# Startup reordering of a routed decoder kernel: split weight and activation loads, first query/key product moved ahead, context splits spread over the attention loop, deeper row ring

A Trainium2 kernel in raw Bass, reviewed for correctness before it was run.

## The reference

~~~python
import numpy as np
import jax
import jax.numpy as jnp
def _softmax(x, axis=-1):
    return jax.nn.softmax(x, axis=axis)
def _gelu(x):
    return jax.nn.gelu(x, approximate=True)
def _silu(x):
    return jax.nn.silu(x)
def _sigmoid(x):
    return jax.nn.sigmoid(x)
def _layernorm(x, axis=-1, eps=1e-05):
    m = jnp.mean(x, axis=axis, keepdims=True)
    v = jnp.var(x, axis=axis, keepdims=True)
    return (x - m) / jnp.sqrt(v + eps)
def _scatter_add(tgt, idx, src, axis=0):
    return tgt.at[idx].add(src)
def _segment_sum(src, seg, n):
    return jax.ops.segment_sum(src, seg, n)
kernel_name = 'mk_decoder_postln_d1_seqx_r8_3b9038'
def setup_inputs(seed: int=0):
    np.random.seed(seed)
    _w = jnp.asarray
    def _rec_inputs():
        import jax
        import jax.numpy as jnp
        _rk = jax.random.key(seed)
        x = -0.000125 + 0.9999 * jax.random.normal(jax.random.fold_in(_rk, 1), (4, 256, 256), jnp.float32)
        _lenS = 256 - jax.random.randint(jax.random.fold_in(_rk, 7), (4,), 0, max(1, 256 // 4) + 1, jnp.int32)
        _lenS2 = 256 - jax.random.randint(jax.random.fold_in(_rk, 8), (4,), 0, max(1, 256 // 4) + 1, jnp.int32)
        itok_BxS_13_99985 = jax.random.randint(jax.random.fold_in(_rk, 11), (4, 256), 13, 99986, jnp.int32)
        _ctx_2048P = jax.random.normal(jax.random.fold_in(_rk, 12), (4, 16, 256), jnp.float32)
        _ctx_2048c = jax.random.dirichlet(jax.random.fold_in(_rk, 512), 0.3 * jnp.ones((16,), jnp.float32), (4, 256))
        _ctx_2048t = jnp.einsum('bsk,bkd->bsd', _ctx_2048c, _ctx_2048P)
        _ctx_2048t = _ctx_2048t * jax.lax.rsqrt(jnp.mean(jnp.square(_ctx_2048t)) + 1e-12) * 0.953939
        ctx_2048 = 6.82029e-06 + 0.0200006 * (_ctx_2048t + 0.3 * jax.random.normal(jax.random.fold_in(_rk, 612), (4, 256, 256), jnp.float32))
        return (x, itok_BxS_13_99985, ctx_2048)
    x, itok_BxS_13_99985, ctx_2048 = _rec_inputs()
    def _L0_attn_setup():
        import jax, jax.numpy as jnp
        import numpy as np
        HIDDEN = 256
        NUM_HEADS = 16
        HEAD_DIM = HIDDEN // NUM_HEADS
        RANK = 64
        BATCH = 1
        SEQ = 256
        key = jax.random.key(seed)
        k1, k2, k3, k4, k5 = jax.random.split(key, 5)
        s_in = 0.02
        return {'hidden_states': jax.random.normal(k1, (BATCH, SEQ, HIDDEN), jnp.float32), 'Wq': jax.random.normal(k2, (RANK, HIDDEN), jnp.float32) * s_in, 'Wk': jax.random.normal(k3, (RANK, HIDDEN), jnp.float32) * s_in, 'Wv': jax.random.normal(k4, (HIDDEN, HIDDEN), jnp.float32) * s_in, 'Wo': jax.random.normal(k5, (HIDDEN, HIDDEN), jnp.float32) * s_in}
    _L0_attn_all = _L0_attn_setup()
    _L0_attn_in = {k: v for k, v in _L0_attn_all.items() if k in ('Wq', 'Wk', 'Wv', 'Wo')}
    del _L0_attn_all
    def _L0_xattn_setup():
        import jax, jax.numpy as jnp
        import numpy as np
        B, S, D = (4, 512, 256)
        E = 4
        F = 1024 // E
        VOCAB = 12500
        key = jax.random.key(seed)
        k1, k2, k3, k4, k5 = jax.random.split(key, 5)
        hidden_states = jax.random.normal(k1, (B, S, D), dtype=jnp.float32)
        token_ids = jax.random.randint(k2, (B, S), 0, VOCAB, dtype=jnp.int64)
        Wg = jax.random.normal(k3, (E, F, D), dtype=jnp.float32) * 0.02
        Wu = jax.random.normal(k4, (E, F, D), dtype=jnp.float32) * 0.02
        Wd = jax.random.normal(k5, (E, D, F), dtype=jnp.float32) * 0.02
        return {'hidden_states': hidden_states, 'token_ids': token_ids, 'Wg': Wg, 'Wu': Wu, 'Wd': Wd}
    _L0_xattn_all = _L0_xattn_setup()
    _L0_xattn_in = {k: v for k, v in _L0_xattn_all.items() if k in ()}
    del _L0_xattn_all
    def _L0_ffn_setup():
        import jax, jax.numpy as jnp
        import numpy as np
        D_MODEL = 256
        D_FF = 1024
        N_EXPERTS = 4
        B, S = (2, 256)
        key = jax.random.key(seed)
        ks = jax.random.split(key, 6)
        scale = 0.02
        return {'hidden_states': jax.random.normal(ks[0], (B, S, D_MODEL), dtype=jnp.float32), 'Wr': jax.random.normal(ks[1], (D_MODEL, N_EXPERTS), dtype=jnp.float32) * scale, 'br': jnp.zeros((N_EXPERTS,), dtype=jnp.float32), 'Wg': jax.random.normal(ks[2], (N_EXPERTS, D_MODEL, D_FF), dtype=jnp.float32) * scale, 'Wu': jax.random.normal(ks[3], (N_EXPERTS, D_MODEL, D_FF), dtype=jnp.float32) * scale, 'Wd': jax.random.normal(ks[4], (N_EXPERTS, D_FF, D_MODEL), dtype=jnp.float32) * scale}
    _L0_ffn_all = _L0_ffn_setup()
    _L0_ffn_in = {k: v for k, v in _L0_ffn_all.items() if k in ('Wr', 'br', 'Wg', 'Wu', 'Wd')}
    del _L0_ffn_all
    return {'x': x, 'itok_BxS_13_99985': itok_BxS_13_99985, 'ctx_2048': ctx_2048, 'L0_attn_Wq': _L0_attn_in['Wq'], 'L0_attn_Wk': _L0_attn_in['Wk'], 'L0_attn_Wv': _L0_attn_in['Wv'], 'L0_attn_Wo': _L0_attn_in['Wo'], 'L0_ffn_Wr': _L0_ffn_in['Wr'], 'L0_ffn_br': _L0_ffn_in['br'], 'L0_ffn_Wg': _L0_ffn_in['Wg'], 'L0_ffn_Wu': _L0_ffn_in['Wu'], 'L0_ffn_Wd': _L0_ffn_in['Wd']}
def reference(x, itok_BxS_13_99985, ctx_2048, L0_attn_Wq, L0_attn_Wk, L0_attn_Wv, L0_attn_Wo, L0_ffn_Wr, L0_ffn_br, L0_ffn_Wg, L0_ffn_Wu, L0_ffn_Wd):
    import jax
    import jax.numpy as jnp
    def _L0_attn_ref(hidden_states, Wq, Wk, Wv, Wo):
        import jax, jax.numpy as jnp
        import numpy as np
        HIDDEN = 256
        NUM_HEADS = 16
        HEAD_DIM = HIDDEN // NUM_HEADS
        RANK = 64
        BATCH = 1
        SEQ = 256
        b, s, _ = hidden_states.shape
        qf = hidden_states @ Wq.T
        kf = hidden_states @ Wk.T
        head_f = jnp.ones((NUM_HEADS, RANK), hidden_states.dtype)
        scores = jnp.einsum('hr,bir,bjr->bhij', head_f, qf, kf)
        attn = jax.nn.softmax(scores.astype(jnp.float32), axis=-1).astype(hidden_states.dtype)
        v = (hidden_states @ Wv.T).reshape(b, s, NUM_HEADS, HEAD_DIM).transpose(0, 2, 1, 3)
        out = jnp.einsum('bhij,bhjd->bhid', attn, v)
        out = out.transpose(0, 2, 1, 3).reshape(b, s, HIDDEN)
        return out @ Wo.T
    def _L0_xattn_ref(hidden_states, token_ids, Wg, Wu, Wd):
        import jax, jax.numpy as jnp
        import numpy as np
        B, S, D = (4, 512, 256)
        E = 4
        F = 1024 // E
        VOCAB = 12500
        tokens_per_expert = VOCAB // E
        tid = jnp.clip(token_ids, 0, VOCAB - 1)
        expert_ids = jnp.minimum(tid // tokens_per_expert, E - 1)
        out = jnp.zeros_like(hidden_states)
        for e in range(E):
            g = jax.nn.silu(jnp.einsum('bsd,fd->bsf', hidden_states, Wg[e]))
            u = jnp.einsum('bsd,fd->bsf', hidden_states, Wu[e])
            y = jnp.einsum('bsf,df->bsd', g * u, Wd[e])
            out = jnp.where((expert_ids == e)[..., None], y, out)
        return out
    def _L0_ffn_ref(hidden_states, Wr, br, Wg, Wu, Wd):
        import jax, jax.numpy as jnp
        import numpy as np
        D_MODEL = 256
        D_FF = 1024
        N_EXPERTS = 4
        B, S = (2, 256)
        b, s, d = hidden_states.shape
        x = hidden_states.reshape(-1, d)
        logits = x @ Wr + br
        probs = jax.nn.softmax(logits, axis=-1)
        top_w, top_idx = jax.lax.top_k(probs, 1)
        g = jnp.einsum('td,edf->tef', x, Wg)
        u = jnp.einsum('td,edf->tef', x, Wu)
        h = jax.nn.silu(g) * u
        y = jnp.einsum('tef,efd->ted', h, Wd)
        sel = jnp.take_along_axis(y, top_idx[:, :, None], axis=1)[:, 0]
        out = sel * top_w
        return out.reshape(b, s, d)
    x = _layernorm(x + _L0_attn_ref(x, L0_attn_Wq, L0_attn_Wk, L0_attn_Wv, L0_attn_Wo), axis=-1)
    x = _layernorm(x + _L0_xattn_ref(x, itok_BxS_13_99985, ctx_2048, ctx_2048, ctx_2048), axis=-1)
    x = _layernorm(x + _L0_ffn_ref(x, L0_ffn_Wr, L0_ffn_br, L0_ffn_Wg, L0_ffn_Wu, L0_ffn_Wd), axis=-1)
    return x
_drawn_inputs = setup_inputs
def setup_inputs(seed=0):
    import zlib
    import numpy as np
    out = dict(_drawn_inputs(seed))
    spreads = {'L0_ffn_br': (0.0, 0.8)}
    factors = {'L0_attn_Wq': 6.098,
     'L0_attn_Wk': 5.497,
     'L0_attn_Wv': 4.701,
     'L0_attn_Wo': 4.74,
     'L0_ffn_Wr': 5.688,
     'L0_ffn_Wg': 4.804,
     'L0_ffn_Wu': 4.728,
     'L0_ffn_Wd': 4.749}
    for name, (base, spread) in spreads.items():
        noise = np.random.default_rng([zlib.crc32(name.encode()), seed]).standard_normal(out[name].shape)
        drawn = base * np.exp(spread * noise) if base else spread * noise
        out[name] = jnp.asarray(drawn.astype(out[name].dtype))
    for name, factor in factors.items():
        out[name] = (out[name] * factor).astype(out[name].dtype)
    return out
~~~

## The kernel before

This version passed the check below.

Parts that the change does not touch are left out, as marked.

~~~python
from contextlib import ExitStack
import numpy as np
import concourse.bass as bass
from concourse import mybir
ALU = mybir.AluOpType
ACT = mybir.ActivationFunctionType
AX = mybir.AxisListType
F32 = mybir.dt.float32
F32R = mybir.dt.float32r
BF16 = mybir.dt.bfloat16
I32 = mybir.dt.int32
P = 128
D = 256
DK = D // P
BATCH, SEQ = 4, 256
TOKENS = BATCH * SEQ
CHUNKS = TOKENS // P
RANK = 64
E = 4
VOCAB = 12500
PER_EXPERT = VOCAB // E
F = 1024
NQ = 4
FQ = F // NQ
T = (TOKENS + E * (P - 1)) // P
EPS = 1e-5
FAR = float(1 << 20)
TOK, LOG, ROW = D, D + 1, 264
REGION = TOKENS
BLOCKS2 = (E - 1) * (REGION // P) + T
RING = 4
PIECE = 512
GU = DK * 2 * FQ
CHUNK = GU + (FQ // P) * D
SLOTS = 3
CTX_CHUNK = (E // 2) * DK * D
N_CTX = 2
def route_kernel(nc, aw, xT_in, x_in, ids_in, wr_in, br_in, ctx_in, wffn_in, out):
    scr1 = nc.dram_tensor("x1_sorted", (T * P, ROW), F32).ap()
    scr2 = nc.dram_tensor("x2_sorted", (BLOCKS2 * P, ROW), F32).ap()
    with ExitStack() as ctx:
        def sb(name, shape, dt=F32):
            return ctx.enter_context(nc.sbuf_tensor(name, shape, dt))
        def sem(name):
            return ctx.enter_context(nc.semaphore(name))
        w_hi = sb("w_hi", [P, 2 * E * CHUNK], F32R)
        w_lo = sb("w_lo", [P, 2 * E * CHUNK], F32R)
        xr = sb("xr", [P, T * 2 * D], F32R)
        hT = sb("hT", [P, 2, 2, FQ], F32R)
        stage = sb("stage", [P, SLOTS, CHUNK])
        arena = sb("arena", [P, 9984])
        rows = sb("rows", [P, T, ROW])
        ring = sb("ring", [P, RING, ROW])
        gate = sb("gate", [P, 2, FQ])
        hid = sb("hid", [P, 2, FQ])
        x2T = sb("x2T", [P, D])
        padrow = sb("padrow", [P, ROW])
        ident = sb("ident", [P, P])
        below = sb("below", [P, P], BF16)
        ones = sb("ones", [P, P], BF16)
        ids = sb("ids", [P, CHUNKS], I32)
        wr = sb("wr", [P, DK, E])
        br = sb("br", [1, E])
# ... lines 64 to 110 left out
        def carve(n):
            cut[0] += n
            return arena[:, cut[0] - n:cut[0]]
        xT = carve(DK * TOKENS).rearrange("p (k n) -> p k n", k=DK)
        xn = carve(CHUNKS * D).rearrange("p (c d) -> p c d", c=CHUNKS)
        awt = carve(DK * (2 * RANK + 2 * D))
        wqk = awt[:, 0:DK * 2 * RANK].rearrange("p (k n) -> p k n", k=DK)
        wv = awt[:, 256:256 + DK * D].rearrange("p (k n) -> p k n", k=DK)
        woT = awt[:, 768:768 + DK * D].rearrange("p (k n) -> p k n", k=DK)
        wvo = carve(DK * D).rearrange("p (k n) -> p k n", k=DK)
        zt = carve(2 * 2 * D).rearrange("p (b c d) -> p b c d", b=2, c=2)
        at = carve(2 * 2 * SEQ).rearrange("p (b i j) -> p b i j", b=2, i=2)
        aT = carve(2 * 2 * SEQ).rearrange("p (b j i) -> p b j i", b=2, j=2)
        qk = carve(2 * 2 * SEQ).rearrange("p (b w i) -> p b w i", b=2, w=2)[0:RANK]
        acc = arena[:, 0:T * D].rearrange("p (t d) -> p t d", t=T)
        ctx_hi, ctx_lo = xr[:, 0:E * DK * D], xr[:, E * DK * D:2 * E * DK * D]
        X1T = 2 * E * DK * D
        def x1T(t, part):
            o = X1T + (t % 2) * 2 * D + part * D
            return xr[:, o:o + D]
        def x2s(t, part):
            o = t * 2 * D + part * D
            return xr[:, o:o + D]
        bank = [ctx.enter_context(nc.psum_tensor(f"bank{i}", [P, 512], F32)) for i in range(8)]
        pQK, pZ, pS, pT, pO, pR1, pW = bank[0], bank[1], bank[2:4], bank[4], bank[5], bank[6], bank[7]
        pX, pG, pH, pY, pC, pL, pR = bank[0], bank[1], bank[2], bank[3], bank[4], bank[5], bank[6]
        fX = [bank[0], bank[7]]
        fA, fH, fY = [bank[1], bank[5]], [bank[2], bank[6]], [bank[3], bank[4]]
        d_aw, d_xT, d_x, d_ids, d_wr = (sem(n) for n in ("d_aw", "d_xT", "d_x", "d_ids", "d_wr"))
        d_init1, d_init2 = sem("d_init1"), sem("d_init2")
        d_chunk = [sem(f"d_chunk{i}") for i in range(SLOTS)]
        d_rows = [sem(f"d_rows{t}") for t in range(T)]
        d_scat = [sem(f"d_scat{i}") for i in range(RING)]
        consts = sem("consts")
        pad_ready = sem("pad_ready")
        wvo_done, wvo_copied = sem("wvo_done"), sem("wvo_copied")
        m1_ready, r1_done, route1 = sem("m1_ready"), sem("r1_done"), sem("route1")
        qk_done, z_done, s_done, t_done, o_done = (sem(n) for n in ("qk_done", "z_done", "s_done", "t_done", "o_done"))
        qk_copied, z_copied, exp_done, aT_copied = (sem(n) for n in ("qk_copied", "z_copied", "exp_done", "aT_copied"))
        negmax_ready, o_read = sem("negmax_ready"), sem("o_read")
        var_ready, rstd_ready, row_ready = sem("var_ready"), sem("rstd_ready"), sem("row_ready")
        split_hi, split_lo = sem("split_hi"), sem("split_lo")
        dve_step = sem("dve_step")
        x_done, xhi_done, xlo_done, g_done = (sem(n) for n in ("x_done", "xhi_done", "xlo_done", "g_done"))
        silu_done, h_done, ht_done, hhi_done, hlo_done = (
            sem(n) for n in ("silu_done", "h_done", "ht_done", "hhi_done", "hlo_done"))
        y_done, y_read = sem("y_done"), sem("y_read")
        x2_ready, c_done, c_copied = sem("x2_ready"), sem("c_done"), sem("c_copied")
        l_done, mask_ready, r_done, slot_ready = (sem(n) for n in ("l_done", "mask_ready", "r_done", "slot_ready"))
        n_done, tables = sem("n_done"), sem("tables")
        lexp_done, topw_ready = sem("lexp_done"), sem("topw_ready")
        out_ready = sem("out_ready")
        LN1, LN2, LN3 = 0, BATCH, BATCH + T
        def scat(n):
            return d_scat[n % RING], 16 * (n // RING + 1)
        def pieces(n):
            return CTX_CHUNK // PIECE if n < N_CTX else CHUNK // PIECE
# ... lines 168 to 177 left out
                    got.append((src, ctx_hi[:, o:o + PIECE], ctx_lo[:, o:o + PIECE]))
                else:
                    q, e = divmod(n - N_CTX, E)
                    o = ((q % 2) * E + e) * CHUNK + i * PIECE
                    got.append((src, w_hi[:, o:o + PIECE], w_lo[:, o:o + PIECE]))
            return got
        all_pieces = [(n, i) + p for n in range(N_CTX + NQ * E) for i, p in enumerate(piece_list(n))]
        CTX_PIECES = pieces_to(N_CTX)
        Q_PIECES = E * pieces(N_CTX)
        share = [0, 0, 1, 2, 1, 2, 1, 2, 1, 2, 0]
        assert sum(share) == Q_PIECES and len(share) == T
        def quarter_pieces(q, t):
            a = CTX_PIECES + q * Q_PIECES + sum(share[:t])
            return range(a, a + share[t])
        items = [(q, t) for q in range(NQ) for t in range(T)]
        block = ctx.enter_context(nc.Block())
        @block.sync
        def _(sp):
            sp.dma_start(awt, aw).then_inc(d_aw, 16)
            sp.dma_start(ids[:], ids_in).then_inc(d_ids, 16)
            sp.dma_start(xT, xT_in.rearrange("p (k n) -> p k n", k=DK)).then_inc(d_xT, 16)
            sp.dma_start(xn, x_in.rearrange("p (c d) -> p c d", c=CHUNKS)).then_inc(d_x, 16)
            def load_chunk(n):
                if n >= SLOTS:
                    sp.wait_ge(split_lo, pieces_to(n - SLOTS + 1))
                src = ctx_in[:, n * CTX_CHUNK:(n + 1) * CTX_CHUNK] if n < N_CTX else wffn_in[n - N_CTX]
                sp.dma_start(stage[:, n % SLOTS, 0:pieces(n) * PIECE], src).then_inc(d_chunk[n % SLOTS], 16)
            for n in range(N_CTX + 2):
                load_chunk(n)
            sp.dma_start(wr[:], wr_in.rearrange("p (k n) -> p k n", k=DK)).then_inc(d_wr, 16)
            sp.dma_start(br[:], br_in).then_inc(d_wr, 16)
            sp.wait_ge(pad_ready, 1)
            sp.dma_start(scr2.rearrange("(p r) c -> p r c", p=P),
                         padrow[:].unsqueeze(1).broadcast_to([P, BLOCKS2, ROW])).then_inc(d_init2, 16)
            load_chunk(N_CTX + 2)
            for n in range(CHUNKS):
                sp.wait_ge(*scat(n))
            for t in range(T):
                sp.dma_start(rows[:, t, :], scr1[t * P:(t + 1) * P, :]).then_inc(d_rows[t], 16)
            load_chunk(N_CTX + 3)
            for n in range(N_CTX + 4, N_CTX + 7):
                load_chunk(n)
            for n in range(CHUNKS, CHUNKS + T):
                sp.wait_ge(*scat(n))
            sp.wait_ge(tables, 2)
            for t in range(T):
                r = sp.value_load(row2[0:1, t:t + 1], min_val=0, max_val=(BLOCKS2 - 1) * P)
                sp.dma_start(rows[:, t, :], scr2[bass.ds(r, P), :]).then_inc(d_rows[t], 16)
            for n in range(N_CTX + 7, N_CTX + NQ * E):
                load_chunk(n)
            for n in range(CHUNKS + T, CHUNKS + 2 * T):
                sp.wait_ge(*scat(n))
        @block.gpsimd
        def _(pool):
# ... lines 232 to 235 left out
            g = nc.gpsimd
            const(g.memset(padrow[:], 0.0))
            const(g.memset(ident[:], 1.0))
            const(g.memset(below[:], 1.0))
# ... lines 240 to 248 left out
            const(g.iota(prio[:], pattern=[[-1, E]], base=E, channel_multiplier=0,
                         allow_small_or_imprecise_dtypes=True))
            const(g.iota(base2[:], pattern=[[REGION, E]], base=0, channel_multiplier=0,
                         allow_small_or_imprecise_dtypes=True))
            pool.wait_ge(consts, const.n)
            g.memset(padrow[:, TOK:TOK + 1], FAR).then_inc(pad_ready, 1)
            const(g.affine_select(out=ident[:], in_=ident[:], compare_op=ALU.is_equal, fill=0.0, base=0,
                                  pattern=[[-1, P]], channel_multiplier=1))
            const(g.affine_select(out=below[:], in_=below[:], compare_op=ALU.is_gt, fill=0.0, base=0,
                                  pattern=[[1, P]], channel_multiplier=-1))
            def split(k):
                _, _, src, hi, lo = all_pieces[k]
                pool.wait_ge(split_hi, k + 1)
                g.tensor_tensor(out=lo, in0=src, in1=hi.bitcast(F32), op=ALU.subtract).then_inc(split_lo, 1)
            def root(n, buf, width):
                pool.wait_ge(var_ready, n + 1)
                g.tensor_tensor(out=rstd[:, buf, 0:width], in0=mv[:, buf, 0:width, 1], in1=mhalf[:, 0:width],
                                op=ALU.pow).then_inc(rstd_ready, 1)
            for k in range(CTX_PIECES):
                split(k)
            pool.wait_ge(route1, 1)
            pool.wait_ge(d_init1, 16)
            done = CTX_PIECES
            for b in range(BATCH):
                root(LN1 + b, b % 2, 2)
                for i in range(2):
                    c = 2 * b + i
                    pool.wait_ge(row_ready, c + 1)
                    g.indirect_dma_start(out=scr1, out_offset=bass.IndirectOffsetOnAxis(ap=slot1[:, c:c + 1], axis=0),
                                         in_=ring[:, c % RING, :], in_offset=None, bounds_check=T * P - 1,
                                         oob_is_err=False).then_inc(d_scat[c % RING], 16)
                split(done)
                done += 1
            pool.wait_ge(d_init2, 16)
            for i in range(T + 4):
                if 1 <= i <= T:
                    root(LN2 + i - 1, (i - 1) % 2, 1)
                if 4 <= i:
                    t = i - 4
                    n = CHUNKS + t
                    pool.wait_ge(slot_ready, t + 1)
                    g.indirect_dma_start(out=scr2, out_offset=bass.IndirectOffsetOnAxis(ap=slot2[:, t:t + 1], axis=0),
                                         in_=ring[:, n % RING, :], in_offset=None, bounds_check=E * REGION - 1,
                                         oob_is_err=False).then_inc(d_scat[n % RING], 16)
                if done < CTX_PIECES + Q_PIECES:
                    split(done)
                    done += 1
            assert done == CTX_PIECES + Q_PIECES
            for q in range(NQ):
                for t in range(T):
                    if q < NQ - 1:
                        for k in quarter_pieces(q + 1, t):
                            split(k)
            for t in range(T):
                n = CHUNKS + T + t
                root(LN3 + t, t % 2, 1)
                pool.wait_ge(out_ready, t + 1)
                g.indirect_dma_start(out=out, out_offset=bass.IndirectOffsetOnAxis(ap=outidx[:, t:t + 1], axis=0),
                                     in_=ring[:, n % RING, 0:D], in_offset=None, bounds_check=TOKENS - 1,
                                     oob_is_err=False).then_inc(d_scat[n % RING], 16)
        @block.tensor
        def _(pe):
            mm, tr = nc.tensor.matmul, nc.tensor.transpose
            def split_mm(dst, xhi, xlo, whi, wlo, start, stop):
                mm(dst, xhi, whi, start=start, stop=False)
                mm(dst, xhi, wlo, start=False, stop=False)
                return mm(dst, xlo, whi, start=False, stop=stop)
            pe.wait_ge(d_aw, 16)
            for d in range(DK):
                for k in range(DK):
                    last = mm(pW[:, d * D:(d + 1) * D], wv[:, k, d * P:(d + 1) * P], woT[:, k, :],
                              start=k == 0, stop=k == DK - 1)
            last.then_inc(wvo_done, 1)
            pe.wait_ge(consts, 13)
            pe.wait_ge(m1_ready, CHUNKS)
            R1 = pR1[:, 0:CHUNKS * E]
            mm(R1, below[:], m1[:].rearrange("p c e -> p (c e)"), start=True, stop=False)
            mm(R1, ones[:], m1cum[:, 0:CHUNKS, :].rearrange("p c e -> p (c e)"), start=False, stop=True)
            mm(pR1[:, 64:64 + E], ones[:], m1cum[:, CHUNKS, :], start=True, stop=True).then_inc(r1_done, 1)
            def front(b):
                if b >= 1:
                    pe.wait_ge(qk_copied, 2 * b)
                for k in range(DK):
                    last = mm(pQK[:, 0:SEQ], wqk[:, k, :], xT[:, k, b * SEQ:(b + 1) * SEQ],
                              start=k == 0, stop=k == DK - 1)
                last.then_inc(qk_done, 1)
                pe.wait_ge(wvo_copied, 1)
                if b >= 1:
                    pe.wait_ge(z_copied, b)
                for i in range(2):
                    for k in range(DK):
                        o = b * SEQ + i * P
                        last = mm(pZ[:, i * D:(i + 1) * D], xT[:, k, o:o + P], wvo[:, k, :],
                                  start=k == 0, stop=k == DK - 1)
                last.then_inc(z_done, 1)
                pe.wait_ge(qk_copied, 2 * (b + 1))
                if b >= 2:
                    pe.wait_ge(exp_done, 2 * (b - 1))
                for i in range(2):
                    last = mm(pS[b % 2][:, i * SEQ:(i + 1) * SEQ], qk[:, b % 2, 0, i * P:(i + 1) * P],
                              qk[:, b % 2, 1, :], start=True, stop=True)
                last.then_inc(s_done, 1)
            def back(b):
                pe.wait_ge(exp_done, 2 * (b + 1))
                if b >= 1:
                    pe.wait_ge(aT_copied, b)
                for j in range(2):
                    for i in range(2):
                        last = tr(pT[:, j * SEQ + i * P:j * SEQ + (i + 1) * P],
                                  at[:, b % 2, i, j * P:(j + 1) * P], ident[:])
                last.then_inc(t_done, 1)
                pe.wait_ge(aT_copied, b + 1)
                pe.wait_ge(z_copied, b + 1)
                if b >= 1:
                    pe.wait_ge(o_read, 2 * b)
                for i in range(2):
                    for j in range(2):
                        last = mm(pO[:, i * D:(i + 1) * D], aT[:, b % 2, j, i * P:(i + 1) * P],
                                  zt[:, b % 2, j, :], start=j == 0, stop=j == 1)
                last.then_inc(o_done, 1)
            pe.wait_ge(d_xT, 16)
            front(0)
            for b in range(BATCH):
                if b + 1 < BATCH:
                    front(b + 1)
                back(b)
            def ctx_off(t):
                return pe.value_load(off1[0:1, t:t + 1], min_val=0, max_val=(E - 1) * DK * D)
            def tx(t):
                pe.wait_ge(d_rows[t], 16)
                if t >= 1:
                    pe.wait_ge(xlo_done, t)
                for k in range(DK):
                    last = tr(pX[:, k * P:(k + 1) * P], rows[:, t, k * P:(k + 1) * P], ident[:])
                last.then_inc(x_done, 1)
            def up(t):
                pe.wait_ge(xlo_done, t + 1)
                if t >= 1:
                    pe.wait_ge(h_done, t)
                off = ctx_off(t)
                for k in range(DK):
                    w = bass.ds(off + k * D, D)
                    last = split_mm(pG[:, 0:D], x1T(t, 0)[:, k * P:(k + 1) * P], x1T(t, 1)[:, k * P:(k + 1) * P],
                                    ctx_hi[:, w], ctx_lo[:, w], k == 0, k == DK - 1)
                last.then_inc(g_done, 1)
            def th(t):
                pe.wait_ge(h_done, t + 1)
                if t >= 1:
                    pe.wait_ge(hlo_done, t)
                for k in range(DK):
                    last = tr(pH[:, k * P:(k + 1) * P], hid[:, t % 2, k * P:(k + 1) * P], ident[:])
                last.then_inc(ht_done, 1)
            def down(t):
                pe.wait_ge(hlo_done, t + 1)
# ... lines 403 to 405 left out
                for k in range(DK):
                    w = bass.ds(off + k * D, D)
                    last = split_mm(pY[:, 0:D], hT[:, t % 2, 0, k * P:(k + 1) * P], hT[:, t % 2, 1, k * P:(k + 1) * P],
                                    ctx_hi[:, w], ctx_lo[:, w], k == 0, k == DK - 1)
                last.then_inc(y_done, 1)
            def tc(t):
                pe.wait_ge(x2_ready, t + 1)
                if t >= 1:
                    pe.wait_ge(c_copied, t)
                for k in range(DK):
                    last = tr(pC[:, k * P:(k + 1) * P], ring[:, (CHUNKS + t) % RING, k * P:(k + 1) * P], ident[:])
                last.then_inc(c_done, 1)
            def logits(t):
                pe.wait_ge(c_copied, t + 1)
                if t >= 1:
                    pe.wait_ge(mask_ready, t)
                for k in range(DK):
                    mm(pL[:, 0:E], x2T[:, k * P:(k + 1) * P], wr[:, k, :], start=k == 0, stop=False)
                mm(pL[:, 0:E], one_row[:], br[:], start=False, stop=True).then_inc(l_done, 1)
            def rank(t):
                pe.wait_ge(mask_ready, t + 1)
                if t >= 1:
                    pe.wait_ge(slot_ready, t)
                mm(pR[:, 0:E], below[:], m2[:, t, :], start=True, stop=False)
                mm(pR[:, 0:E], ones[:], m2cum[:, t, :], start=False, stop=True).then_inc(r_done, 1)
            pe.wait_ge(split_lo, CTX_PIECES)
            pe.wait_ge(tables, 1)
            pe.wait_ge(d_wr, 32)
            tx(0)
            for i in range(T + 4):
# ... lines 436 to 439 left out
            pe.wait_ge(slot_ready, T)
            mm(pR[:, 0:E], ones[:], m2cum[:, T, :], start=True, stop=True).then_inc(n_done, 1)
            def ftx(t):
                pe.wait_ge(d_rows[t], 32)
                if t >= 2:
                    pe.wait_ge(xlo_done, T + t - 1)
                for k in range(DK):
                    last = tr(fX[t % 2][:, k * P:(k + 1) * P], rows[:, t, k * P:(k + 1) * P], ident[:])
                last.then_inc(x_done, 1)
            def w_off(t):
                return pe.value_load(off2[0:1, t:t + 1], min_val=0, max_val=(E - 1) * CHUNK)
            def fup(j):
                q, t = items[j]
                if t == 0:
                    pe.wait_ge(split_lo, CTX_PIECES + (q + 1) * Q_PIECES)
                if q == 0:
                    pe.wait_ge(xlo_done, T + t + 1)
# ... lines 457 to 459 left out
                for k in range(DK):
                    w = bass.ds(off + ((q % 2) * E * CHUNK + k * 2 * FQ), 2 * FQ)
                    last = split_mm(fA[j % 2][:, :], x2s(t, 0)[:, k * P:(k + 1) * P], x2s(t, 1)[:, k * P:(k + 1) * P],
                                    w_hi[:, w], w_lo[:, w], k == 0, k == DK - 1)
                last.then_inc(g_done, 1)
            def fth(j):
                pe.wait_ge(h_done, T + j + 1)
                if j >= 2:
                    pe.wait_ge(hlo_done, T + j - 1)
                for k in range(FQ // P):
                    last = tr(fH[j % 2][:, k * P:(k + 1) * P], hid[:, (T + j) % 2, k * P:(k + 1) * P], ident[:])
                last.then_inc(ht_done, 1)
            def fdown(j):
                q, t = items[j]
# ... lines 474 to 478 left out
                for k in range(FQ // P):
                    w = bass.ds(off + ((q % 2) * E * CHUNK + GU + k * D), D)
                    last = split_mm(fY[j % 2][:, 0:D], hT[:, b, 0, k * P:(k + 1) * P], hT[:, b, 1, k * P:(k + 1) * P],
                                    w_hi[:, w], w_lo[:, w], k == 0, k == FQ // P - 1)
                last.then_inc(y_done, 1)
            pe.wait_ge(tables, 2)
            ftx(0)
            ftx(1)
            for i in range(len(items) + 2):
                if i + 2 < T:
                    ftx(i + 2)
                if i < len(items):
                    fup(i)
                if 1 <= i <= len(items):
                    fth(i - 1)
                if i >= 2:
                    fdown(i - 2)
        @block.scalar
        def _(act):
            a = nc.scalar.activation
            act.wait_ge(pad_ready, 1)
            act.dma_start(scr1.rearrange("(p r) c -> p r c", p=P),
                          padrow[:].unsqueeze(1).broadcast_to([P, T, ROW])).then_inc(d_init1, 16)
            def front(b):
                act.wait_ge(qk_done, b + 1)
                if b >= 2:
                    act.wait_ge(s_done, b - 1)
                for w in range(2):
                    a(qk[:, b % 2, w, :], pQK[w * RANK:(w + 1) * RANK, 0:SEQ], ACT.Copy).then_inc(qk_copied, 1)
                act.wait_ge(z_done, b + 1)
                if b >= 2:
                    act.wait_ge(o_done, b - 1)
                a(zt[:, b % 2, :, :].rearrange("p c d -> p (c d)"), pZ[:, :], ACT.Copy).then_inc(z_copied, 1)
            def exps(b):
                act.wait_ge(negmax_ready, b + 1)
                if b >= 2:
                    act.wait_ge(t_done, b - 1)
                for i in range(2):
                    a(at[:, b % 2, i, :], pS[b % 2][:, i * SEQ:(i + 1) * SEQ], ACT.Exp, bias=negmax[:, b % 2, i:i + 1],
                      accum_out=esum[:, b % 2, i:i + 1]).then_inc(exp_done, 1)
            def split(k):
                n, _, src, hi, _ = all_pieces[k]
                act.wait_ge(d_chunk[n % SLOTS], 16 * (n // SLOTS + 1))
                if n >= chunk_of(2, 0):
                    act.wait_ge(y_done, T + ((n - N_CTX) // E - 1) * T)
                a(hi, src, ACT.Copy).then_inc(split_hi, 1)
            front(0)
            exps(0)
            for k in range(CTX_PIECES):
                split(k)
            done = CTX_PIECES
            for b in range(BATCH):
                if b + 1 < BATCH:
                    front(b + 1)
                    exps(b + 1)
                act.wait_ge(t_done, b + 1)
                if b >= 2:
                    act.wait_ge(o_done, b - 1)
                a(aT[:, b % 2, :, :].rearrange("p j i -> p (j i)"), pT[:, :], ACT.Copy).then_inc(aT_copied, 1)
                split(done)
                done += 1
            def xhi(t):
                act.wait_ge(x_done, t + 1)
                if t >= 2:
                    act.wait_ge(g_done, t - 1)
                a(x1T(t, 0), pX[:, 0:D], ACT.Copy).then_inc(xhi_done, 1)
            def silu(t):
                act.wait_ge(g_done, t + 1)
                if t >= 2:
                    act.wait_ge(h_done, t - 1)
                a(gate[:, t % 2, :], pG[:, 0:D], ACT.Silu).then_inc(silu_done, 1)
            def evac(t):
                act.wait_ge(c_done, t + 1)
                if t >= 1:
                    act.wait_ge(l_done, t)
                a(x2T[:], pC[:, 0:D], ACT.Copy).then_inc(c_copied, 1)
            def hhi(t):
                act.wait_ge(ht_done, t + 1)
                if t >= 2:
                    act.wait_ge(y_done, t - 1)
                a(hT[:, t % 2, 0, :], pH[:, 0:D], ACT.Copy).then_inc(hhi_done, 1)
            xhi(0)
            for i in range(T + 2):
                for stage_of, t in ((xhi, i + 1), (silu, i), (evac, i - 2), (hhi, i)):
                    if 0 <= t < T and not (stage_of is xhi and t == 0):
                        stage_of(t)
                if done < CTX_PIECES + Q_PIECES:
                    split(done)
                    done += 1
            def fxhi(t):
                act.wait_ge(x_done, T + t + 1)
                if t == 0:
                    act.wait_ge(y_done, T)
                a(x2s(t, 0), fX[t % 2][:, 0:D], ACT.Copy).then_inc(xhi_done, 1)
            def fsilu(j):
                act.wait_ge(g_done, T + j + 1)
                act.wait_ge(h_done, T + j - 1)
                a(gate[:, (T + j) % 2, :], fA[j % 2][:, 0:FQ], ACT.Silu).then_inc(silu_done, 1)
            def fhhi(j):
                act.wait_ge(ht_done, T + j + 1)
                act.wait_ge(y_done, T + j - 1)
                a(hT[:, (T + j) % 2, 0, :], fH[j % 2][:, 0:FQ], ACT.Copy).then_inc(hhi_done, 1)
            fxhi(0)
            fxhi(1)
            for i in range(len(items) + 1):
# ... lines 584 to 589 left out
                if i < len(items):
                    q, t = items[i]
                    if q + 1 < NQ:
                        for k in quarter_pieces(q + 1, t):
                            split(k)
                if i == 3 * T:
                    a(lexp[:], rows[:, :, LOG:LOG + E], ACT.Exp).then_inc(lexp_done, 1)
        @block.vector
        def _(dve):
# ... lines 599 to 604 left out
            def tile_tables(count_bank, col):
                step(v.tensor_tensor(out=gt[:], in0=count_bank[:, col:col + E].unsqueeze(2).broadcast_to([P, E, CHUNKS]),
                                     in1=fill[:], op=ALU.is_gt))
                step(v.tensor_reduce(out=ntile[:], in_=gt[:], axis=AX.X, op=ALU.add))
                for e in range(1, E):
                    step(v.tensor_tensor(out=first[:, e:e + 1], in0=first[:, e - 1:e], in1=ntile[:, e - 1:e], op=ALU.add))
                step(v.tensor_tensor(out=past[:], in0=tile_no[:].unsqueeze(2).broadcast_to([P, T, E]),
                                     in1=first[:].unsqueeze(1).broadcast_to([P, T, E]), op=ALU.is_ge))
                step(v.tensor_reduce(out=expert[:], in_=past[:, :, 1:E], axis=AX.X, op=ALU.add))
            step(v.memset(first[:], 0.0))
# ... lines 615 to 617 left out
            step(v.memset(ge1[:, 0, :], 1.0))
            dve.wait_ge(d_ids, 16)
            step(v.tensor_copy(idf[:], ids[:]))
            for e in range(1, E):
                step(v.tensor_scalar(out=ge1[:, e, :], in0=idf[:], scalar1=float(e * PER_EXPERT), scalar2=None,
# ... lines 623 to 637 left out
            step(v.tensor_tensor(out=pos1[:], in0=pR1[:, 0:CHUNKS * E].rearrange("p (c e) -> p c e", e=E),
                                 in1=first128[:].unsqueeze(1).broadcast_to([P, CHUNKS, E]), op=ALU.add))
            step(v.tensor_tensor(out=pos1[:], in0=pos1[:], in1=m1[:], op=ALU.mult))
            step(v.tensor_reduce(out=slot1f[:], in_=pos1[:], axis=AX.X, op=ALU.add))
            v.tensor_copy(slot1[:], slot1f[:]).then_inc(route1, 1)
            def maxes(b):
                dve.wait_ge(s_done, b + 1)
                step(v.reduce_max(negmax[:, b % 2, :], pS[b % 2][:, :].rearrange("p (i j) -> p i j", i=2), AX.X))
                v.tensor_scalar(out=negmax[:, b % 2, :], in0=negmax[:, b % 2, :], scalar1=-1.0, scalar2=None,
                                op0=ALU.mult).then_inc(negmax_ready, 1)
            def norm(n, buf, i, row, done):
                dve.wait_ge(rstd_ready, n + 1)
                v.tensor_scalar(out=row, in0=row, scalar1=mv[:, buf, i, 0:1], scalar2=rstd[:, buf, i:i + 1],
                                op0=ALU.subtract, op1=ALU.mult).then_inc(done, 1)
            def moments(buf, width, rowsof):
                for i in range(width):
# ... lines 654 to 658 left out
            maxes(0)
            dve.wait_ge(d_x, 16)
            for b in range(BATCH):
                if b + 1 < BATCH:
# ... lines 663 to 665 left out
                for i in range(2):
                    c = 2 * b + i
                    if c >= RING:
                        dve.wait_ge(*scat(c - RING))
                    v.tensor_copy(ring[:, c % RING, TOK:TOK + 1], tok[:, c:c + 1])
                    v.memset(ring[:, c % RING, LOG:ROW], 0.0)
                    v.scalar_tensor_tensor(out=ring[:, c % RING, 0:D], in0=pO[:, i * D:(i + 1) * D],
                                           scalar=rinv[:, b % 2, i:i + 1], in1=xn[:, c, :],
                                           op0=ALU.mult, op1=ALU.add).then_inc(o_read, 1)
                dve.wait_ge(o_read, 2 * (b + 1))
                moments(b % 2, 2, [ring[:, (2 * b + i) % RING, 0:D] for i in range(2)])
                for i in range(2):
                    norm(LN1 + b, b % 2, i, ring[:, (2 * b + i) % RING, 0:D], row_ready)
            def ring_of(t):
                return (CHUNKS + t) % RING
            def xlo(t):
                dve.wait_ge(xhi_done, t + 1)
# ... lines 683 to 696 left out
            def resid(t):
                dve.wait_ge(y_done, t + 1)
                dve.wait_ge(*scat(CHUNKS + t - RING))
                r = ring[:, ring_of(t), 0:D]
                ins = v.tensor_tensor(out=r, in0=pY[:, 0:D], in1=rows[:, t, 0:D], op=ALU.add)
# ... lines 702 to 741 left out
            step(v.tensor_scalar(out=off2[:], in0=expert[:], scalar1=float(CHUNK), scalar2=None, op0=ALU.mult))
            step(v.tensor_tensor(out=pastf[:], in0=past[:], in1=first[:].unsqueeze(1).broadcast_to([P, T, E]), op=ALU.mult))
            step(v.reduce_max(begun[:], pastf[:], AX.X))
            step(v.tensor_tensor(out=begun[:], in0=tile_no[:], in1=begun[:], op=ALU.subtract))
# ... lines 746 to 774 left out
            def finish(t):
                n = CHUNKS + T + t
                dve.wait_ge(*scat(n - RING))
                dve.wait_ge(y_read, T + 3 * T + t + 1)
                r = ring[:, n % RING, 0:D]
                step(v.scalar_tensor_tensor(out=r, in0=acc[:, t, :], scalar=topw[:, t:t + 1], in1=rows[:, t, 0:D],
                                            op0=ALU.mult, op1=ALU.add))
                moments(t % 2, 1, [r])
            def finish_norm(t):
                norm(LN3 + t, t % 2, 0, ring[:, (CHUNKS + T + t) % RING, 0:D], out_ready)
            fxlo(0)
            fxlo(1)
# ... lines 787 to 801 left out
def kernel(**inputs):
# ... lines 803 to 811 left out
    wg, wu, wd = (np.asarray(inputs[f"L0_ffn_W{c}"]) for c in "gud")
    aw = np.concatenate([rows_first(np.concatenate([wq, wk], 0).T, DK), rows_first(wv, DK), rows_first(wo.T, DK)], 1)
    ctxT = np.concatenate([rows_first(ctx[e].T, DK) for e in range(E)], 1)
    chunks = []
# ... lines 816 to 831 left out
    args = [nc.dram_tensor(n, a.shape, mybir.dt.from_np(a.dtype), kind="ExternalInput").ap() for n, a in arrays.items()]
    out = nc.dram_tensor("out_tokens", (TOKENS, D), F32, kind="ExternalOutput").ap()
# ... lines 834 to 837 left out
~~~

## The change

The edit shortens the start of the kernel. The attention weights and transposed activations arrive in two parts each, so the first query/key product can start on a small load while the rest is in flight. The four context pieces, formerly split into high and low parts before the attention loop, are now split one per batch inside it, and later pieces shift accordingly. The `scr1` fill moves to the sync queue, the ids load moves to the scalar queue, and the row ring grows from four to six slots so that normalisation waits less on scatters.

~~~diff
--- before.py
+++ after.py
@@ -25,11 +25,12 @@
 T = (TOKENS + E * (P - 1)) // P
 EPS = 1e-5
 FAR = float(1 << 20)
 TOK, LOG, ROW = D, D + 1, 264
+QKW = DK * 2 * RANK
 REGION = TOKENS
 BLOCKS2 = (E - 1) * (REGION // P) + T
-RING = 4
+RING = 6
 PIECE = 512
 GU = DK * 2 * FQ
 CHUNK = GU + (FQ // P) * D
 SLOTS = 3
@@ -135,9 +136,10 @@
         pQK, pZ, pS, pT, pO, pR1, pW = bank[0], bank[1], bank[2:4], bank[4], bank[5], bank[6], bank[7]
         pX, pG, pH, pY, pC, pL, pR = bank[0], bank[1], bank[2], bank[3], bank[4], bank[5], bank[6]
         fX = [bank[0], bank[7]]
         fA, fH, fY = [bank[1], bank[5]], [bank[2], bank[6]], [bank[3], bank[4]]
-        d_aw, d_xT, d_x, d_ids, d_wr = (sem(n) for n in ("d_aw", "d_xT", "d_x", "d_ids", "d_wr"))
+        d_aqk, d_avo, d_xT0, d_xT, d_x, d_ids, d_wr = (
+            sem(n) for n in ("d_aqk", "d_avo", "d_xT0", "d_xT", "d_x", "d_ids", "d_wr"))
         d_init1, d_init2 = sem("d_init1"), sem("d_init2")
         d_chunk = [sem(f"d_chunk{i}") for i in range(SLOTS)]
         d_rows = [sem(f"d_rows{t}") for t in range(T)]
         d_scat = [sem(f"d_scat{i}") for i in range(RING)]
@@ -192,11 +194,16 @@
         items = [(q, t) for q in range(NQ) for t in range(T)]
         block = ctx.enter_context(nc.Block())
         @block.sync
         def _(sp):
-            sp.dma_start(awt, aw).then_inc(d_aw, 16)
-            sp.dma_start(ids[:], ids_in).then_inc(d_ids, 16)
-            sp.dma_start(xT, xT_in.rearrange("p (k n) -> p k n", k=DK)).then_inc(d_xT, 16)
+            xT_rows = xT_in.rearrange("p (k n) -> p k n", k=DK)
+            sp.dma_start(awt[:, 0:QKW], aw[:, 0:QKW]).then_inc(d_aqk, 16)
+            sp.dma_start(xT[:, :, 0:SEQ], xT_rows[:, :, 0:SEQ]).then_inc(d_xT0, 16)
+            sp.dma_start(awt[:, QKW:], aw[:, QKW:]).then_inc(d_avo, 16)
+            sp.dma_start(xT[:, :, SEQ:], xT_rows[:, :, SEQ:]).then_inc(d_xT, 16)
+            sp.wait_ge(pad_ready, 1)
+            sp.dma_start(scr1.rearrange("(p r) c -> p r c", p=P),
+                         padrow[:].unsqueeze(1).broadcast_to([P, T, ROW])).then_inc(d_init1, 16)
             sp.dma_start(xn, x_in.rearrange("p (c d) -> p c d", c=CHUNKS)).then_inc(d_x, 16)
             def load_chunk(n):
                 if n >= SLOTS:
                     sp.wait_ge(split_lo, pieces_to(n - SLOTS + 1))
@@ -205,9 +212,8 @@
             for n in range(N_CTX + 2):
                 load_chunk(n)
             sp.dma_start(wr[:], wr_in.rearrange("p (k n) -> p k n", k=DK)).then_inc(d_wr, 16)
             sp.dma_start(br[:], br_in).then_inc(d_wr, 16)
-            sp.wait_ge(pad_ready, 1)
             sp.dma_start(scr2.rearrange("(p r) c -> p r c", p=P),
                          padrow[:].unsqueeze(1).broadcast_to([P, BLOCKS2, ROW])).then_inc(d_init2, 16)
             load_chunk(N_CTX + 2)
             for n in range(CHUNKS):
@@ -263,13 +269,11 @@
             def root(n, buf, width):
                 pool.wait_ge(var_ready, n + 1)
                 g.tensor_tensor(out=rstd[:, buf, 0:width], in0=mv[:, buf, 0:width, 1], in1=mhalf[:, 0:width],
                                 op=ALU.pow).then_inc(rstd_ready, 1)
-            for k in range(CTX_PIECES):
-                split(k)
             pool.wait_ge(route1, 1)
             pool.wait_ge(d_init1, 16)
-            done = CTX_PIECES
+            done = 0
             for b in range(BATCH):
                 root(LN1 + b, b % 2, 2)
                 for i in range(2):
                     c = 2 * b + i
@@ -312,9 +316,19 @@
             def split_mm(dst, xhi, xlo, whi, wlo, start, stop):
                 mm(dst, xhi, whi, start=start, stop=False)
                 mm(dst, xhi, wlo, start=False, stop=False)
                 return mm(dst, xlo, whi, start=False, stop=stop)
-            pe.wait_ge(d_aw, 16)
+            def qk_of(b):
+                if b >= 1:
+                    pe.wait_ge(qk_copied, 2 * b)
+                for k in range(DK):
+                    last = mm(pQK[:, 0:SEQ], wqk[:, k, :], xT[:, k, b * SEQ:(b + 1) * SEQ],
+                              start=k == 0, stop=k == DK - 1)
+                last.then_inc(qk_done, 1)
+            pe.wait_ge(d_aqk, 16)
+            pe.wait_ge(d_xT0, 16)
+            qk_of(0)
+            pe.wait_ge(d_avo, 16)
             for d in range(DK):
                 for k in range(DK):
                     last = mm(pW[:, d * D:(d + 1) * D], wv[:, k, d * P:(d + 1) * P], woT[:, k, :],
                               start=k == 0, stop=k == DK - 1)
@@ -326,13 +340,9 @@
             mm(R1, ones[:], m1cum[:, 0:CHUNKS, :].rearrange("p c e -> p (c e)"), start=False, stop=True)
             mm(pR1[:, 64:64 + E], ones[:], m1cum[:, CHUNKS, :], start=True, stop=True).then_inc(r1_done, 1)
             def front(b):
                 if b >= 1:
-                    pe.wait_ge(qk_copied, 2 * b)
-                for k in range(DK):
-                    last = mm(pQK[:, 0:SEQ], wqk[:, k, :], xT[:, k, b * SEQ:(b + 1) * SEQ],
-                              start=k == 0, stop=k == DK - 1)
-                last.then_inc(qk_done, 1)
+                    qk_of(b)
                 pe.wait_ge(wvo_copied, 1)
                 if b >= 1:
                     pe.wait_ge(z_copied, b)
                 for i in range(2):
@@ -365,10 +375,10 @@
                     for j in range(2):
                         last = mm(pO[:, i * D:(i + 1) * D], aT[:, b % 2, j, i * P:(i + 1) * P],
                                   zt[:, b % 2, j, :], start=j == 0, stop=j == 1)
                 last.then_inc(o_done, 1)
+            front(0)
             pe.wait_ge(d_xT, 16)
-            front(0)
             for b in range(BATCH):
                 if b + 1 < BATCH:
                     front(b + 1)
                 back(b)
@@ -495,11 +505,9 @@
                     fdown(i - 2)
         @block.scalar
         def _(act):
             a = nc.scalar.activation
-            act.wait_ge(pad_ready, 1)
-            act.dma_start(scr1.rearrange("(p r) c -> p r c", p=P),
-                          padrow[:].unsqueeze(1).broadcast_to([P, T, ROW])).then_inc(d_init1, 16)
+            act.dma_start(ids[:], ids_in).then_inc(d_ids, 16)
             def front(b):
                 act.wait_ge(qk_done, b + 1)
                 if b >= 2:
                     act.wait_ge(s_done, b - 1)
@@ -523,11 +531,9 @@
                     act.wait_ge(y_done, T + ((n - N_CTX) // E - 1) * T)
                 a(hi, src, ACT.Copy).then_inc(split_hi, 1)
             front(0)
             exps(0)
-            for k in range(CTX_PIECES):
-                split(k)
-            done = CTX_PIECES
+            done = 0
             for b in range(BATCH):
                 if b + 1 < BATCH:
                     front(b + 1)
                     exps(b + 1)
~~~

## The check

The check is the build for the chip, then a run in the instruction-level simulator with its race detector on. The run must end, and the outputs must be finite and agree with the reference within bounds. The ways it can end:

A. it passes
B. a data race: two accesses to the same memory (SBUF, PSUM or DRAM) that nothing orders, a PSUM bank conflict among them
C. a semaphore race: a wait that different increments can meet, or an increment or clear that is not ordered with a wait and can change what the wait sees
D. deadlock or hang: instructions wait on each other for ever, whether the build finds the cycle, the simulator stops, or the run times out
E. NaN or inf turns up in an output or on the way
F. wrong values: finite, but they differ from the reference by more than the check allows
G. a read of memory that was never written or still holds another tile's data, or an access out of bounds
H. the build refuses the kernel: no space, an operand or instruction that the hardware rules do not allow, or a check of the builder such as low-precision accumulation
I. the chip stops the program with an error

## The review, before the run

**Split counts.** `CTX_CHUNK` is 1024, so `CTX_PIECES` = 4. `CHUNK` is 1536, so `Q_PIECES` = 4·3 = 12 and the target is 16.
- Pool starts at `done = 0`, makes 4 splits in the batch loop and has T+4 = 15 later trips for the other 12. The assert holds.
- ScalarE makes 4, then has T+2 = 13 trips for 12. Both engines reach 16 before `quarter_pieces(1, t)`.
- TensorE's `pe.wait_ge(split_lo, CTX_PIECES)` before `tx(0)` is met inside the batch loop. ScalarE reaches `xhi(0)` only after its own four, so nothing circles there.

**Sync queue order.**
- `load_chunk(3)` waits for `split_lo` 2 and `load_chunk(4)` for 4. Pieces 0 to 3 use chunks 0 and 1, which are loaded without a wait.
- The `scr2` fill now sits behind Pool's second batch trip. Pool waits for `d_init2` only after all four, so there is no cycle.
- Chunk 5 needs 7 splits, which is Pool trip i=2. Pieces 13 to 15 read it at trips 9 to 11.
- Chunks 6, 7 and 8 need 10, 13 and 16, all reached by trip 11 without help from the sync queue.

**Late Pool splits (trips 8 to 11 are new).** Pool trip i's split needs ScalarE trip i. That trip runs `evac(i-2)`, which needs `root(LN2+i-2)` from Pool trip i-1. `resid(t)` with six slots waits for scatter 2+t; for t≥6 that is Pool trip t-2. All dependencies point backwards.

**Ring.**
- Each reuse waits on `scat(n - RING)`: chunks 6 and 7 on scatters 0 and 1, `resid(t)` on 2+t, `finish(t)` on 13+t.
- The next scatter on a `d_scat` semaphore follows VectorE's wait for the previous one, so the increments cannot mix.
- Eight chunks fill all six slots in phase one, so the pad columns from `v.memset(ring[:, c % RING, LOG:ROW], 0.0)` exist everywhere.
- 8 is not a multiple of 6, so a bare `t % RING` would break. Every visible use goes through `ring_of`, `(CHUNKS + t) % RING`, `(CHUNKS + T + t) % RING`, `n % RING`, `c % RING` or `(2 * b + i) % RING`.
- `mv` and `rstd` reuse does not lean on the dropped scatter waits, because `norm` waits for `rstd_ready`.

**Split loads.**
- `QKW` = 256 matches `wqk`'s columns. `wv` and `woT` start at 256 and 768, behind `d_avo`.
- `qk_of(0)` and `front(0)` read only columns 0 to 255 of each k, behind `d_xT0`. Batches 1 to 3 follow `pe.wait_ge(d_xT, 16)`.
- The two xT loads interleave (256–1023 and 1280–2047 against 0–255 and 1024–1279). They share no byte, though a detector that used bounding ranges would object.

**PSUM.** The early product uses bank 0, the weight product bank 7 and the routing counts bank 6. Bank 0 is rewritten only after `qk_copied`. Phase-two reuse of banks is ordered by the same waits as before.

**Fills and ids.** `scr1` is filled after `pad_ready`, and Pool still waits for `d_init1`. VectorE still waits for `d_ids`. No visible ScalarE operation needs the dropped `pad_ready` wait.

**Context operands.** ScalarE writes `ctx_hi`. Pool waits `split_hi` k+1, writes `ctx_lo` and raises `split_lo`, on which TensorE waits. They do not overlap the `x1T` columns.

**Space, the place that deserves least trust.** The visible SBUF tensors come to about 208,500 bytes per partition, 2,112 more than before. The Trainium skill's SBUF page gives about 208 KiB (212,992 bytes) usable. About 4,400 bytes remain for the hidden small tensors. Their uses suggest roughly 3,000 to 3,700 bytes with padding, which is tight but likely to fit.

**Numerics.** The arithmetic is unchanged.

Chances: A 86%, B 4%, C 1%, D 2%, E 0.5%, F 1%, G 1%, H 4%, I 0.5%.

Forecast: A

## The result

The version passed the check.

## An earlier try

An earlier version of this change failed with a semaphore race:

~~~text
SemaphoreRace: PE (I-590) waits for semaphore $100 d_aw >= 16, which can be met by SP (I-52) (incremented it to 16) and also by SP (I-54) (incremented it to 32): on hardware the wait may pass after either.
~~~

From that version to this one:

~~~diff
--- before.py
+++ after.py
@@ -131,19 +131,20 @@
             return xr[:, o:o + D]
         def x2s(t, part):
             o = t * 2 * D + part * D
             return xr[:, o:o + D]
         bank = [ctx.enter_context(nc.psum_tensor(f"bank{i}", [P, 512], F32)) for i in range(8)]
         pQK, pZ, pS, pT, pO, pR1, pW = bank[0], bank[1], bank[2:4], bank[4], bank[5], bank[6], bank[7]
         pX, pG, pH, pY, pC, pL, pR = bank[0], bank[1], bank[2], bank[3], bank[4], bank[5], bank[6]
         fX = [bank[0], bank[7]]
         fA, fH, fY = [bank[1], bank[5]], [bank[2], bank[6]], [bank[3], bank[4]]
-        d_aw, d_xT, d_x, d_ids, d_wr = (sem(n) for n in ("d_aw", "d_xT", "d_x", "d_ids", "d_wr"))
+        d_aqk, d_avo, d_xT0, d_xT, d_x, d_ids, d_wr = (
+            sem(n) for n in ("d_aqk", "d_avo", "d_xT0", "d_xT", "d_x", "d_ids", "d_wr"))
         d_init1, d_init2 = sem("d_init1"), sem("d_init2")
         d_chunk = [sem(f"d_chunk{i}") for i in range(SLOTS)]
         d_rows = [sem(f"d_rows{t}") for t in range(T)]
         d_scat = [sem(f"d_scat{i}") for i in range(RING)]
         consts = sem("consts")
         pad_ready = sem("pad_ready")
         wvo_done, wvo_copied = sem("wvo_done"), sem("wvo_copied")
         m1_ready, r1_done, route1 = sem("m1_ready"), sem("r1_done"), sem("route1")
         qk_done, z_done, s_done, t_done, o_done = (sem(n) for n in ("qk_done", "z_done", "s_done", "t_done", "o_done"))
@@ -189,21 +190,21 @@
         assert sum(share) == Q_PIECES and len(share) == T
         def quarter_pieces(q, t):
             a = CTX_PIECES + q * Q_PIECES + sum(share[:t])
             return range(a, a + share[t])
         items = [(q, t) for q in range(NQ) for t in range(T)]
         block = ctx.enter_context(nc.Block())
         @block.sync
         def _(sp):
             xT_rows = xT_in.rearrange("p (k n) -> p k n", k=DK)
-            sp.dma_start(awt[:, 0:QKW], aw[:, 0:QKW]).then_inc(d_aw, 16)
-            sp.dma_start(xT[:, :, 0:SEQ], xT_rows[:, :, 0:SEQ]).then_inc(d_xT, 16)
-            sp.dma_start(awt[:, QKW:], aw[:, QKW:]).then_inc(d_aw, 16)
+            sp.dma_start(awt[:, 0:QKW], aw[:, 0:QKW]).then_inc(d_aqk, 16)
+            sp.dma_start(xT[:, :, 0:SEQ], xT_rows[:, :, 0:SEQ]).then_inc(d_xT0, 16)
+            sp.dma_start(awt[:, QKW:], aw[:, QKW:]).then_inc(d_avo, 16)
             sp.dma_start(xT[:, :, SEQ:], xT_rows[:, :, SEQ:]).then_inc(d_xT, 16)
             sp.wait_ge(pad_ready, 1)
             sp.dma_start(scr1.rearrange("(p r) c -> p r c", p=P),
                          padrow[:].unsqueeze(1).broadcast_to([P, T, ROW])).then_inc(d_init1, 16)
             sp.dma_start(xn, x_in.rearrange("p (c d) -> p c d", c=CHUNKS)).then_inc(d_x, 16)
             def load_chunk(n):
                 if n >= SLOTS:
                     sp.wait_ge(split_lo, pieces_to(n - SLOTS + 1))
                 src = ctx_in[:, n * CTX_CHUNK:(n + 1) * CTX_CHUNK] if n < N_CTX else wffn_in[n - N_CTX]
@@ -317,22 +318,22 @@
                 mm(dst, xhi, wlo, start=False, stop=False)
                 return mm(dst, xlo, whi, start=False, stop=stop)
             def qk_of(b):
                 if b >= 1:
                     pe.wait_ge(qk_copied, 2 * b)
                 for k in range(DK):
                     last = mm(pQK[:, 0:SEQ], wqk[:, k, :], xT[:, k, b * SEQ:(b + 1) * SEQ],
                               start=k == 0, stop=k == DK - 1)
                 last.then_inc(qk_done, 1)
-            pe.wait_ge(d_aw, 16)
-            pe.wait_ge(d_xT, 16)
+            pe.wait_ge(d_aqk, 16)
+            pe.wait_ge(d_xT0, 16)
             qk_of(0)
-            pe.wait_ge(d_aw, 32)
+            pe.wait_ge(d_avo, 16)
             for d in range(DK):
                 for k in range(DK):
                     last = mm(pW[:, d * D:(d + 1) * D], wv[:, k, d * P:(d + 1) * P], woT[:, k, :],
                               start=k == 0, stop=k == DK - 1)
             last.then_inc(wvo_done, 1)
             pe.wait_ge(consts, 13)
             pe.wait_ge(m1_ready, CHUNKS)
             R1 = pR1[:, 0:CHUNKS * E]
             mm(R1, below[:], m1[:].rearrange("p c e -> p (c e)"), start=True, stop=False)
@@ -370,19 +371,19 @@
                 pe.wait_ge(z_copied, b + 1)
                 if b >= 1:
                     pe.wait_ge(o_read, 2 * b)
                 for i in range(2):
                     for j in range(2):
                         last = mm(pO[:, i * D:(i + 1) * D], aT[:, b % 2, j, i * P:(i + 1) * P],
                                   zt[:, b % 2, j, :], start=j == 0, stop=j == 1)
                 last.then_inc(o_done, 1)
             front(0)
-            pe.wait_ge(d_xT, 32)
+            pe.wait_ge(d_xT, 16)
             for b in range(BATCH):
                 if b + 1 < BATCH:
                     front(b + 1)
                 back(b)
             def ctx_off(t):
                 return pe.value_load(off1[0:1, t:t + 1], min_val=0, max_val=(E - 1) * DK * D)
             def tx(t):
                 pe.wait_ge(d_rows[t], 16)
                 if t >= 1:
~~~

## Which parts matter

Each of these was run through the same check:

- the change without its part at lines 499 to 529 (from `act.wait_ge(pad_ready, 1)`) of the kernel before: failed with a data race ("RaceCondition: Single-core race (core 0) / WRITE(x1_sorted) without proper synchronization with prior op WRITE(x1_sorted) that updates d_init1 to 16, but this WRITE only waited on d_init1 >= 0. Both are SDMA packets (numbered per (queue, engine) ring, over the whole run, in the order their producers registered them): prior is packets on HWDGE queue of Activation (qActDynamicHW) engines 0,1,2,3,4,5,6,7,8,9,10,11,12,13,14,15 (#0 on engine 0); current is packets on HWDGE queue of SP (qSPDynamicHW) engines 0,1,2,3,4,5,6,7,8,9,10,11,12,13,14,15 (#4 on engine ")

## Why

**One semaphore per early load.** This is the only difference from the earlier try. The earlier try issued both halves of `awt` on `d_aw` with nothing ordering the second after the first. TensorE's `pe.wait_ge(d_aw, 16)` could then be met by either increment, and the run stopped with that semaphore race. The Trainium skill's DMA page gives the reason: a DMA's count arrives in parts from several engines, so a second DMA in flight can fill the count of the first.

The passing version gives each of these four loads its own name. `d_aqk` and `d_xT0` stand before `qk_of(0)`, `d_avo` before the `wv`/`woT` product, and `d_xT` after `front(0)`. Both pairs changed together. The tool named only `d_aw`, so failure of the `d_xT` pair alone is not run, though its form was the same.

Two loads may share a name where the only wait is for the total. The code does that with `pe.wait_ge(d_wr, 32)`, and it passed.

**The fill moved, not copied.** `scr1` is now filled on the sync queue after `pad_ready`, and Pool still waits `d_init1` before scattering. With the ScalarE part left out, both queues filled `x1_sorted`. The run failed with a data race of two writes. The SP packet is `#4`, which fits the fifth DMA of that queue, the new fill. That part also holds the `ids` load and the removal of the early splits, so the run says nothing about either.

**Splits moved on both engines.** ScalarE and Pool each make one split per batch, so Pool's `root(LN1 + b, ...)` comes before its wait for split b.

Suppose only ScalarE had moved:
- Pool, before its batch loop, would wait at split 1 for the second `split_hi`.
- ScalarE makes that split in trip b=1, after `exps(2)`, which needs `maxes(2)`.
- VectorE appears to make `maxes(2)` in its trip b=1 (those lines are left out), after `norm(LN1 + 0, ...)`, which waits for Pool's first `root`.

That would be a cycle. It is not run.

**Counts and sync order.** Four splits in the batch loop and twelve later make 16, as the assert demands. Sync's `load_chunk(3)` and `load_chunk(4)` wait for 2 and 4 splits. The `xn` load and the `scr1` fill stand ahead of both, so the batch loop has what it needs from that queue. Chunk 5 needs 7 splits (Pool trip 2), and its pieces 13 to 15 are used in trips 9 to 11.

**Ring of six.** In the lines shown, a used slot takes a new row only after a wait of the form `dve.wait_ge(*scat(n - RING))`, and thresholds follow `16 * (n // RING + 1)`. Successive scatters on one `d_scat` semaphore are therefore ordered by VectorE's wait, which is what the two `d_aw` loads lacked. Eight chunks pass through all six slots, so the `LOG:ROW` memset reaches each of them. A ring deeper than eight would leave slots without it (not run).

**Space and overlap.** The build accepted the extra 2,112 bytes per partition. The detector accepted the two interleaved `xT` loads.

**Not settled.** No run isolates the ring change, the load order or Pool's half of the split move. No time is shown. The left-out lines hold some waits, so the argument there rests on the pass.

## On a chip

Nothing shown says whether the reordering saves time on a chip, nor how many SBUF bytes remain free. The Trainium skill's ScalarE activation page reports `exp` measured up to 165 ULP off, and nothing shown measures agreement with the reference on hardware.

## The review in hindsight

The forecast was right. It rested on tracing many of the moved waits and counts: the split totals, the chunk thresholds 2, 4, 7, 10, 13 and 16, and the ring's `scat(n - RING)` waits. The build closed the space doubt, and the detector closed the doubt about bounding ranges on the `xT` loads.

There are two real gaps. Under "Split loads" it wrote that the early product reads its columns "behind `d_xT0`", but did not say why separate semaphores are needed. Two increments on one name with a wait for the first is the slip that failed the earlier try. It applied that reasoning to the ring ("the increments cannot mix") but not to the loads, the newest place for it.

It also traced the late Pool splits but not the four in the batch loop. There ScalarE's move needs Pool's, through `root` and `norm`.

## What to carry to other kernels

When one load is cut into two so that work can start on the first half, give each half its own semaphore, or wait only for the total: a wait for 16 that either of two unordered DMAs can meet is a race. When a write moves from one queue to another, check that the old copy is gone, since two fills of one DRAM tensor that nothing orders are a data race.
